# A change to a kernel

A Trainium2 kernel in raw Bass. Each change is traced through the code before it is run; then its result is given, and at the end why.

## The inputs

From the reference program:

~~~python
kernel_name = 'mk_seq_postln_d2_jaxref_r4_39dff5'
~~~

The reference program's inputs, by name, type and shape:

~~~text
L0_attn_x: float32 [2, 2048, 256]
L0_attn_wq: float32 [256, 256]
L0_attn_wk: float32 [64, 256]
L0_attn_wv: float32 [64, 256]
L0_attn_wo: float32 [256, 256]
L0_ffn_router_w: float32 [256, 8]
L0_ffn_router_b: float32 [8]
L0_ffn_w_c_fc: float32 [8, 256, 1024]
L0_ffn_b_c_fc: float32 [8, 1, 1024]
L0_ffn_w_gate: float32 [8, 256, 1024]
L0_ffn_b_gate: float32 [8, 1, 1024]
L0_ffn_w_c_proj: float32 [8, 1024, 256]
L0_ffn_b_c_proj: float32 [8, 1, 256]
L1_attn_wq: float32 [256, 256]
L1_attn_w_down: float32 [256, 128]
L1_attn_wk_up: float32 [128, 256]
L1_attn_wv_up: float32 [128, 256]
L1_attn_wo: float32 [256, 256]
L1_ffn_wqkv: float32 [2, 256, 1536]
L1_ffn_q_scale: float32 [2, 64]
L1_ffn_k_scale: float32 [2, 64]
L1_ffn_wo: float32 [2, 512, 256]
L1_ffn_ln_g: float32 [2, 256]
L1_ffn_ln_b: float32 [2, 256]
L1_ffn_w1: float32 [2, 256, 1364]
L1_ffn_b1: float32 [2, 1364]
L1_ffn_w2: float32 [2, 682, 256]
L1_ffn_b2: float32 [2, 256]
~~~

## The kernel

This version passes the check below. Parts that the changes do not touch are left out, as marked.

~~~python
from contextlib import ExitStack
import numpy as np
import concourse.bass as bass
from concourse import mybir
F32 = mybir.dt.float32
F32R = mybir.dt.float32r
BF16 = mybir.dt.bfloat16
U32 = mybir.dt.uint32
ALU = mybir.AluOpType
ACT = mybir.ActivationFunctionType
AX = mybir.AxisListType.X
ds = bass.ds
P = 128
B, S, D = 2, 2048, 256
TOK = B * S
NT = TOK // P
KC = D // P
CH = 512
CPB = S // CH
SUB = CH // P
NH, HD = 16, 16
GRP = 4
NG = NH // GRP
NIT = B * NG
NKV = 4
VW = 2 * HD
# ... lines 27 to 29 left out
class Semaphores:
# ... lines 31 to 36 left out
    def start(self):
        for s, first in self.new:
            if first:
                self.nc.gpsimd.sem_inc(s, first)
# ... lines 41 to 48 left out
def wait_apart(eng, semaphore, value, fence):
    eng.wait_ge(semaphore, value + 1)
    eng.sem_inc(fence, 1)
def layer0_projections(nc, sem, xT, wqT, wkT, wvT, qh, ql, kh, kl, vs):
    NKD = NKV * HD
    STORES = 2 * KC + 2 + SUB
    with ExitStack() as ctx:
        sb = lambda n, s, t: ctx.enter_context(nc.sbuf_tensor("A_" + n, s, t))
# ... lines 57 to 65 left out
        bank = [ctx.enter_context(nc.psum_tensor(f"A_b{i}", [P, CH], F32)) for i in range(8)]
# ... lines 67 to 69 left out
        fence = sem("A_fence")
        mm_done, hi_done, lo_done, ones_set = sem("A_mm"), sem("A_hi"), sem("A_lo"), sem("A_ones")
# ... lines 72 to 75 left out
        def _(pool):
            for w, src in ((wq, wqT), (wk, wkT), (wv, wvT)):
                pool.dma_start(w[:], src.rearrange("(kc p) n -> p kc n", p=P)).then_inc(w_in, 16)
            with pool.Fori(0, TOK // CH // 2) as pair:
                for u in range(2):
                    wait_apart(pool, x_used, pair * 2 + u + 1, fence)
                    pool.dma_start(x[:, u], xT_v[:, :, ds(pair * (2 * CH) + u * CH, CH)]).then_inc(x_in[u], 16)
        @block.tensor
        def _(pe):
            pe.sem_inc(x_used, 2)
            pe.wait_ge(w_in, 48)
            with pe.Fori(0, TOK // CH // 2) as pair:
                for u in range(2):
# ... lines 89 to 101 left out
                    last.then_inc(mm_done, 1)
                    pe.drain().then_inc(x_used, 1)
        @block.scalar
        def _(act):
            act.wait_ge(ones_set, 2)
            with act.Fori(0, TOK // CH // 2) as pair:
                for u in range(2):
                    n = pair * 2 + u
                    act.wait_ge(mm_done, n + 2)
# ... lines 111 to 120 left out
        def _(dve):
            dve.sem_inc(banks_used, 2)
# ... lines 123 to 152 left out
def attention(nc, sem, tag, nk, qh, ql, kh, kl, vs, mask_qk, mask_kq, ident_bf, ident, m_rows, ot):
    R = 4 * HD
# ... lines 155 to 169 left out
    with ExitStack() as ctx:
        sb = lambda n, s, t: ctx.enter_context(nc.sbuf_tensor(tag + n, s, t))
# ... lines 172 to 192 left out
        m_out, m_in, fence = sem(tag + "m_out"), sem(tag + "m_in"), sem(tag + "fence")
# ... lines 194 to 201 left out
        def _(pool):
            for dst, src in ((mqk, mask_qk), (mkq, mask_kq), (idb, ident_bf)):
                pool.dma_start(dst[:], src).then_inc(c_in, 16)
            pool.dma_start(idf[:], ident).then_inc(c_in, 16)
            def load(i, s):
                for r, (a, c) in enumerate(((qh, kh), (qh, kl), (ql, kh), (ql, kl))):
# ... lines 208 to 210 left out
                    pool.dma_start(ks[s][r * HD:(r + 1) * HD, :, :].bitcast(F32),
                                   c[ds(i * (nk * HD), nk * HD), :].rearrange("(h e) t -> e h t", e=HD)
                                   ).then_inc(q_in[s], 16)
                pool.dma_start(v[s][:], vs[ds(i * S, S), :].rearrange("(kb p) (h e) -> p kb h e", p=P, e=VW)
# ... lines 215 to 217 left out
            with pool.Fori(0, NIT // 2 - 1) as pair:
                for s in range(2):
                    wait_apart(pool, ld_free, pair * 2 + s + 1, fence)
                    load(pair * 2 + s + 2, s)
        @block.sync
        def _(sp):
# ... lines 224 to 229 left out
            def outs(i):
                for c in range(NC4):
                    sp.wait_ge(o_done, i * NC4 + c + 3)
                    sp.dma_start(ot[ds(i * P, P), c * CH:(c + 1) * CH], o[:, c % 2]).then_inc(o_out[c % 2], 16)
# ... lines 234 to 244 left out
        def _(pe):
            def maxima(i, s, a, z):
                for j in range(a, z):
                    qb, kc, w, heads = pieces[j]
# ... lines 249 to 251 left out
                    for n, h in enumerate(heads):
# ... lines 253 to 261 left out
            def weigh(i, s, t):
# ... lines 263 to 268 left out
                for h in range(GRP):
                    last = pe.matmul(po[qc % 2][VW * h:VW * (h + 1), off:CH], v[s][:, kb, h % nk],
# ... lines 271 to 333 left out
        def _(dve):
            def maxima(i, a, z):
                for j in range(a, z):
                    qb, kc, w, heads = pieces[j]
                    dve.wait_ge(s_max, i * NP + j + 2)
                    dve.tensor_reduce(mpart[:, heads[0]:heads[-1] + 1, qb, kc],
                                      pm[j % 2][:, 0:len(heads) * w].rearrange("p (h k) -> p h k", k=w),
# ... lines 341 to 345 left out
            def m_lo(i):
                dve.wait_ge(mh_done, i + 2)
                dve.scalar_tensor_tensor(mlo[:], pm[0][0:GRP * NQ, 0:P], -1.0, mhi[:].bitcast(F32),
                                         ALU.mult, ALU.subtract).then_inc(ml_done, 1)
# ... lines 350 to 363 left out
            dve.sem_inc(max_done, 2)
            dve.sem_inc(o_done, 1)
            dve.sem_inc(pv_done, 2)
# ... lines 367 to 376 left out
                for s in range(2):
                    step(pair * 2 + s, True)
            step(NIT - 2, True)
            step(NIT - 1, False)
E_, HID_E = 8, 1024
TOPK = 2
CAP = int(1.2 * TOPK * S // E_)
ROWS = B * CAP
class Chain:
    def __init__(self, eng, semaphore, per):
        self.eng, self.sem, self.per, self.n, self.base = eng, semaphore, per, 0, 0
    def start(self, i):
        self.base, self.n = i * self.per, 0
    def link(self, ins):
        self.n += 1
        ins.then_inc(self.sem, 1)
# ... lines 393 to 406 stand in the diff
        xnT = sb("xnT", [P, KC, CH], F32)
        st = sb("st", [P, SUB, 6], F32)
        mv = sb("mv", [P, SUB, 2], F32)
        sd = sb("sd", [P, SUB], F32)
        rs = sb("rs", [P, SUB], F32)
        eps = sb("eps", [P, 1], F32)
        idf = sb("idf", [P, P], F32)
        rw = sb("rw", [P, KC, E_], F32)
        rb = sb("rb", [P, E_], F32)
        pb = [ctx.enter_context(nc.psum_tensor(f"{tag}pb{i}", [P, CH], F32)) for i in range(5)]
        w_in, a_in = sem(tag + "w_in", 0), [sem(f"{tag}a_in{u}", 0) for u in range(2)]
        c_ready, mm_done = sem(tag + "c_ready"), sem(tag + "mm_done")
# ... lines 419 to 425 stand in the diff
        def chunks(eng, body):
            with eng.Fori(0, B) as b:
                with eng.Fori(0, CPB // 2) as pair:
                    for u in range(2):
                        body(b * CPB + pair * 2 + u, b, pair, u)
        @block.gpsimd
        def _(pool):
            pool.dma_start(wo[:], woT.rearrange("(kc p) n -> p kc n", p=P)).then_inc(w_in, 16)
            pool.dma_start(idf[:], ident).then_inc(w_in, 16)
            pool.memset(eps[:], EPS).then_inc(eps_set, 1)
            if router:
                pool.dma_start(rw[:], router[0].rearrange("(kc p) n -> p kc n", p=P)).then_inc(w_in, 16)
                pool.dma_start(rb[:], router[1]).then_inc(w_in, 16)
# ... lines 439 to 459 stand in the diff
                    pe.wait_ge(n_done, n + 2)
                    for c in range(KC):
                        for s in range(SUB):
                            last = pe.transpose(pb[2 + c][:, s * P:(s + 1) * P], xn[:, s, c * P:(c + 1) * P], idf[:])
                    last.then_inc(t_done, 1)
                    pe.wait_ge(xt_done, n + 2)
                    for s in range(SUB):
                        for c in range(KC):
                            last = pe.matmul(pb[4][:, s * E_:(s + 1) * E_], xnT[:, c, s * P:(s + 1) * P], rw[:, c],
                                             start=c == 0, stop=c == KC - 1)
                    last.then_inc(lg_done, 1)
            chunks(pe, body)
        @block.scalar
        def _(act):
            act.wait_ge(eps_set, 2)
            def body(n, b, pair, u):
# ... lines 476 to 481 stand in the diff
                    for c in range(KC):
                        last = act.activation(xnT[:, c], pb[2 + c][:], ACT.Copy)
                    last.then_inc(xt_done, 1)
# ... lines 485 to 499 stand in the diff
                                             X[:, ds(n * SUB + 2 * k, 2), :], ALU.add)
                    ch.link(last)
                for s in range(SUB):
                    last = dve.bn_stats(st[:, s], y[:, s])
                ch.link(last)
                dve.sem_inc(fence, 1)
                for s in range(SUB):
                    last = dve.bn_aggr(mv[:, s], st[:, s])
                last.then_inc(var_done, 1)
                dve.wait_ge(sd_done, n + 2)
                ch.link(dve.reciprocal(rs[:], sd[:]))
                dve.wait_ge(x_copied, n + 1)
                if router:
                    dve.wait_ge(t_done, n + 1)
                if xp is not None:
                    dve.wait_ge(st_done, n * (16 * SUB) + 1)
                for s in range(SUB):
                    last = dve.tensor_scalar(xn[:, s], y[:, s], mv[:, s, 0:1], rs[:, s:s + 1], ALU.subtract, ALU.mult)
                    if s == SUB - 1:
                        last.then_inc(n_done, 1)
                    else:
                        ch.link(last)
                if router:
                    dve.wait_ge(lg_done, n + 2)
                    ch.link(dve.tensor_tensor(router[2][:, ds(n * SUB, SUB), :],
                                              pb[4][:, 0:SUB * E_].rearrange("p (s e) -> p s e", e=E_),
                                              rb[:].unsqueeze(1).to_broadcast([P, SUB, E_]), ALU.add))
                ch.end()
            chunks(dve, body)
# ... lines 529 to 541 stand in the diff
    QT = S // P
    SEQ = NK * QT
    with ExitStack() as ctx:
        sb = lambda n, s, t: ctx.enter_context(nc.sbuf_tensor("D_" + n, s, t))
        m8 = sb("m8", [P, NT, 8], F32)
        i8 = sb("i8", [P, NT, 8], U32)
        ixf = sb("ixf", [P, NK, NT], F32)
        oh = sb("oh", [P, B, NK, QT, E_], F32)
        trs = sb("trs", [P, P], F32)
        on = sb("on", [P, P], F32)
        io = sb("io", [P, E_], F32)
        ca = sb("ca", [P, B, SEQ, E_], F32)
        cb = sb("cb", [P, B, SEQ, E_], F32)
        pos = sb("pos", [P, B, SEQ, E_], F32)
        pf = sb("pf", [P, B, NK, QT], F32)
        base = sb("base", [P, B, NK, QT], F32)
        of = sb("of", [P, B, NK, QT], F32)
        g = sb("g", [P, B, NK, QT], F32)
        dif = sb("dif", [P, NT], F32)
        e2 = sb("e2", [P, NT], F32)
        den = sb("den", [P, NT], F32)
        pc = ctx.enter_context(nc.psum_tensor("D_pc", [P, CH], F32))
        pt = ctx.enter_context(nc.psum_tensor("D_pt", [P, CH], F32))
        c_in, dch, oh_done, cum_done = sem("D_c_in", 0), sem("D_dch"), sem("D_oh"), sem("D_cum")
# ... lines 566 to 569 left out
        def _(sp):
            for dst, src in ((trs, tri), (on, ones), (io, iota8)):
# ... lines 572 to 584 left out
        def _(dve):
            n = [0]
            def link(ins):
                n[0] += 1
                ins.then_inc(dch, 1)
                dve.wait_ge(dch, n[0] + 1)
            dve.wait_ge(c_in, 48)
            for t in range(NT):
                last = dve.max(m8[:, t], LG[:, t])
            link(last)
            for t in range(NT):
                last = dve.max_index(i8[:, t], m8[:, t], LG[:, t])
            link(last)
# ... lines 598 to 600 left out
            link(last)
            for b in range(B):
                for k in range(NK):
                    last = dve.tensor_tensor(
                        oh[:, b, k], io[:].unsqueeze(1).to_broadcast([P, QT, E_]),
                        ixf[:, k, b * QT:(b + 1) * QT].unsqueeze(2).to_broadcast([P, QT, E_]), ALU.is_equal)
            last.then_inc(oh_done, 1)
            dve.wait_ge(cum_done, 2)
            tot = pt[:].rearrange("p (b s e) -> p b s e", b=B, e=E_)
            link(dve.memset(ca[:, :, 0:1], 0.0))
            link(dve.tensor_copy(ca[:, :, 1:SEQ], tot[:, :, 0:SEQ - 1]))
            a, c, step = ca, cb, 1
            while step < SEQ:
                dve.tensor_copy(c[:, :, 0:step], a[:, :, 0:step])
                link(dve.tensor_tensor(c[:, :, step:SEQ], a[:, :, step:SEQ], a[:, :, 0:SEQ - step], ALU.add))
                a, c, step = c, a, step * 2
            link(dve.tensor_tensor(pos[:], pc[:].rearrange("p (b s e) -> p b s e", b=B, e=E_), a[:], ALU.add))
            link(dve.tensor_tensor(c[:], pos[:], oh[:].rearrange("p b k t e -> p b (k t) e"), ALU.mult))
            link(dve.tensor_reduce(pf[:].rearrange("p b k t -> p b (k t)"), c[:], AX, ALU.add))
            for b in range(B):
                for k in range(NK):
                    last = dve.tensor_scalar(base[:, b, k], ixf[:, k, b * QT:(b + 1) * QT], float(ROWS),
                                             float(b * CAP - 1), ALU.mult, ALU.add)
            link(last)
            link(dve.tensor_scalar(of[:], pf[:], float(CAP), float(E_ * ROWS), ALU.is_gt, ALU.mult))
            link(dve.tensor_scalar(g[:], pf[:], float(CAP), None, ALU.min))
            link(dve.tensor_tensor(of[:], of[:], pf[:], ALU.add))
# ... lines 628 to 630 left out
            link(dve.tensor_scalar(den[:], e2[:], 1.0, None, ALU.add))
            link(dve.reciprocal(prob[:, 0], den[:]))
            link(dve.tensor_tensor(prob[:, 1], e2[:], prob[:, 0], ALU.mult))
HT = HID_E // P
XT = -(-ROWS // P)
LAST = ROWS - (XT - 1) * P
def experts(nc, sem, X, slot_s, ein, eout, wfc, bfc, wgate, bgate, wproj, bproj, ident):
    chunks = [(t, min(SUB, XT - t)) for t in range(0, XT, SUB)]
    NCH = len(chunks)
# ... lines 640 to 642 left out
    with ExitStack() as ctx:
        sb = lambda n, s, t: ctx.enter_context(nc.sbuf_tensor("E_" + n, s, t))
# ... lines 645 to 663 left out
        fence = sem("E_fence")
# ... lines 665 to 669 left out
        def _(pool):
            for b in range(B):
                for k in range(TOPK):
                    for q in range(S // P):
                        pool.indirect_dma_start(ein, bass.IndirectOffsetOnAxis(slot_s[:, b, k, q:q + 1], 0),
                                                X[:, b * (S // P) + q], None, bounds_check=E_ * ROWS - 1,
                                                oob_is_err=False).then_inc(sent, 16)
            pool.wait_ge(sent, 16 * B * TOPK * (S // P))
            def load(e, s):
# ... lines 679 to 687 left out
                pool.dma_start(bp[:, s], bproj[ds(e, 1), :].to_broadcast([P, D])).then_inc(e_in[s], 16)
            with pool.Fori(0, E_ // 2) as pair:
                for s in range(2):
                    wait_apart(pool, e_used, pair * 2 + s + 1, fence)
                    load(pair * 2 + s, s)
        def every(eng, body):
            with eng.Fori(0, E_ // 2) as pair:
                for s in range(2):
                    e = pair * 2 + s
                    for c, (t, k) in enumerate(chunks):
                        body(pair, e, s, c, t, k, width(t, k), e * NCH + c, (s * NCH + c) % 2)
        @block.tensor
        def _(pe):
            pe.sem_inc(e_used, 2)
            pe.wait_ge(c_in, 16)
            def body(pair, e, s, c, t, k, w, q, par):
# ... lines 704 to 728 left out
                if c == NCH - 1:
                    pe.wait_ge(o_done, q + 2)
                    pe.sem_inc(e_used, 1)
# ... lines 732 to 737 left out
            def body(pair, e, s, c, t, k, w, q, par):
                act.wait_ge(t_done, q + 2)
                for h in range(KC):
                    last = act.activation(xT[:, par, h, 0:w], pT[h][:, 0:w], ACT.Copy)
                last.then_inc(xt_done, 1)
                for ht in range(HT):
                    act.wait_ge(hg_done, q * HT + ht + 2)
                    act.activation(hs[:, ht % 2, 0:w], pH[ht % 2][:, 0:w], ACT.Identity, bias=bf[:, s, ht:ht + 1]
                                   ).then_inc(hs_done, 1)
                    if ht == 0:
                        act.wait_ge(o_mm, q + 1)
                    else:
                        silu(q, ht - 1, w)
                silu(q, HT - 1, w)
            every(act, body)
        @block.vector
        def _(dve):
            dve.sem_inc(z_done, 2)
            dve.sem_inc(a_done, 2)
            def body(pair, e, s, c, t, k, w, q, par):
                for ht in range(HT):
                    dve.wait_ge(hs_done, q * HT + ht + 2)
                    dve.wait_ge(a_done, q * HT + ht + 2)
                    dve.scalar_tensor_tensor(z[:, ht % 2, 0:w], pG[ht % 2][:, 0:w], bg[:, s, ht:ht + 1],
                                             hs[:, ht % 2, 0:w], ALU.add, ALU.mult).then_inc(z_done, 1)
                dve.wait_ge(o_mm, q + 2)
                dve.wait_ge(o_out, e * (16 * (NCH + 1)) + 16 * c + 1)
                for j in range(k):
                    r = min(P, ROWS - (t + j) * P)
                    last = dve.tensor_tensor(ob[0:r, j], pO[j // 2][0:r, j % 2 * D:(j % 2 + 1) * D], bp[0:r, s], ALU.add)
                last.then_inc(o_done, 1)
            every(dve, body)
        @block.sync
        def _(sp):
            sp.dma_start(idf[:], ident).then_inc(c_in, 16)
            def body(pair, e, s, c, t, k, w, q, par):
                sp.wait_ge(o_done, q + 2)
                rows = e * ROWS + t * P
                whole = k if w == k * P else k - 1
                sp.dma_start(eout[ds(rows, whole * P), :].rearrange("(t p) c -> p t c", p=P), ob[:, 0:whole]
                             ).then_inc(o_out, 16)
                if whole < k:
                    sp.dma_start(eout[ds(rows + whole * P, LAST), :], ob[0:LAST, whole]).then_inc(o_out, 16)
            every(sp, body)
            sp.wait_ge(o_out, 16 * (NCH + 1) * E_ + 1)
def combine_and_project(nc, sem, X, eout, slot_g, prob, cos, sin, wq, wqs, wdown, wk, wks, wv, ident,
# ... lines 784 to 786 left out
    RJ = 2 * KC
    PER = 1 + (SUB - 1) + 2 * RJ + 3
    STORES = 2 * RJ + SUB
    with ExitStack() as ctx:
        sb = lambda n, s, t: ctx.enter_context(nc.sbuf_tensor("F_" + n, s, t))
        Y = sb("Y", [P, NT, TOPK, D], F32)
        y = sb("y", [P, SUB, D], F32)
        xn = sb("xn", [P, SUB, D], F32)
# ... lines 795 to 800 left out
        eps = sb("eps", [P, 1], F32)
# ... lines 802 to 806 left out
        si = sb("si", [P, S], F32)
# ... lines 808 to 813 left out
        pb = [ctx.enter_context(nc.psum_tensor(f"F_pb{i}", [P, CH], F32)) for i in range(8)]
        c_in, got, eps_set = sem("F_c_in", 0), sem("F_got", 0), sem("F_eps")
        var_done, sd_done, n_done, x_copied = sem("F_var"), sem("F_sd"), sem("F_n"), sem("F_xc")
        t_done, xt_done, l_done, lat_done = sem("F_t"), sem("F_xt"), sem("F_l"), sem("F_lat")
        r_mm, r_read, r_done, hi_done, lo_done = sem("F_rmm"), sem("F_rr"), sem("F_r"), sem("F_hi"), sem("F_lo")
        v_mm, v_done, stored, dch, fence = sem("F_vmm"), sem("F_v"), sem("F_st"), sem("F_dch"), sem("F_fence")
        sem.start()
        block = ctx.enter_context(nc.Block())
        def chunks(eng, body):
            with eng.Fori(0, B) as b:
                with eng.Fori(0, CPB) as c:
                    body(b * CPB + c, b, c)
        @block.gpsimd
        def _(pool):
            pool.memset(eps[:], EPS).then_inc(eps_set, 1)
            pool.memset(v[:], 1.0).then_inc(eps_set, 1)
# ... lines 830 to 836 left out
        def _(pe):
            pe.wait_ge(c_in, 16 * 9)
            def body(n, b, c):
                pe.wait_ge(n_done, n + 2)
# ... lines 841 to 869 left out
        def _(act):
            act.wait_ge(eps_set, 3)
            def body(n, b, c):
                act.wait_ge(var_done, n + 2)
                act.activation(sd[:], mv[:, :, 1], ACT.Sqrt, bias=eps[:]).then_inc(sd_done, 1)
                act.wait_ge(n_done, n + 2)
                act.activation(X[:, ds(n * SUB, SUB), :], xn[:], ACT.Copy).then_inc(x_copied, 1)
# ... lines 877 to 882 left out
                act.activation(lat[:], pb[2][0:LAT], ACT.Copy).then_inc(lat_done, 1)
# ... lines 884 to 894 left out
        def _(dve):
            ch = Chain(dve, dch, 2 * SUB + 2 + SUB - 1 + RJ - 1)
            dve.wait_ge(c_in, 16 * 9)
            dve.wait_ge(got, 16 * NT * TOPK)
            dve.sem_inc(r_read, 2)
            def body(n, b, c):
# ... lines 901 to 915 left out
                dve.sem_inc(fence, 1)
                for s in range(SUB):
                    last = dve.bn_aggr(mv[:, s], st[:, s])
                last.then_inc(var_done, 1)
# ... lines 920 to 923 left out
                for s in range(SUB):
                    last = dve.tensor_scalar(xn[:, s], y[:, s], mv[:, s, 0:1], rs[:, s:s + 1], ALU.subtract, ALU.mult)
                    if s == SUB - 1:
                        last.then_inc(n_done, 1)
# ... lines 928 to 947 left out
        def _(sp):
            sp.dma_start(idf[:], ident).then_inc(c_in, 16)
# ... lines 950 to 955 left out
            sp.dma_start(si[:], sin).then_inc(c_in, 16)
            vs_v = vs.rearrange("(bb g t) e -> bb t g e", bb=B, g=NG)
            def body(n, b, c):
                sp.wait_ge(lo_done, n + 2)
                for j in range(RJ):
                    for dst, src in (((qh, hi), (ql, lo)) if j < KC else ((kh, hi), (kl, lo))):
                        sp.dma_start(dst[ds(b * D + j % KC * P, P), ds(c * CH, CH)], src[:, j].bitcast(F32)
                                     ).then_inc(stored, 16)
                sp.wait_ge(v_done, n + 2)
                for s in range(SUB):
                    sp.dma_start(vs_v[ds(b, 1), ds(c * CH + s * P, P)].rearrange("o t g e -> (o t) g e"),
                                 v[:, s]).then_inc(stored, 16)
            chunks(sp, body)
            sp.wait_ge(stored, 16 * STORES * (TOK // CH) + 1)
LH, LD = 8, 64
# ... lines 971 to 976 left out
PADS = S + 1
# ... lines 978 to 984 left out
def local_projections(nc, sem, tag, xp, wqkv, tab, scales, ident, qT, kT, ve):
    W2 = 2 * INNER
    NB = 2 * LH
    with ExitStack() as ctx:
        sb = lambda n, s, t: ctx.enter_context(nc.sbuf_tensor(tag + n, s, t))
# ... lines 990 to 995 left out
        R = sb("R", [P, 2, WIN, LD], F32)
# ... lines 997 to 1013 left out
        v_done, stored, dch = sem(tag + "v"), [sem(f"{tag}st{u}") for u in range(2)], sem(tag + "dch")
# ... lines 1015 to 1023 left out
        def _(sp):
            sp.dma_start(w[:], wqkv.rearrange("(kc p) n -> p kc n", p=P)).then_inc(c_in, 16)
            sp.dma_start(tb[:], tab.rearrange("(k w p) d -> p k w d", p=P, w=WIN)).then_inc(c_in, 16)
            sp.dma_start(sc[:].rearrange("p k d -> p (k d)"), scales.to_broadcast([P, 2 * LD])).then_inc(c_in, 16)
            sp.dma_start(idf[:], ident).then_inc(c_in, 16)
            def body(m, b, pair):
                for u in range(2):
                    sp.wait_ge(t_done, m * 2 + u + 1)
                    row = b * PADS + pair * (2 * P) + u * P
                    sp.dma_start(h[:, u, 0:P], xp[ds(row + 1, P), 0:P]).then_inc(h_in[u], 16)
                    sp.dma_start(h[:, u, P:D], xp[ds(row, P), P:D]).then_inc(h_in[u], 16)
                for u in range(2):
                    sp.wait_ge(ev_done, m * 2 + u + 2)
                    col = P + pair * (2 * P) + u * P
                    sp.dma_start(qT[ds(b * INNER, INNER), ds(pair * (2 * P) + u * P, P)].rearrange(
                        "(g p) t -> p g t", p=P), tT[:, u, 0]).then_inc(stored[u], 16)
                    sp.dma_start(kT[ds(b * INNER, INNER), ds(col, P)].rearrange("(g p) t -> p g t", p=P), tT[:, u, 1]
                                 ).then_inc(stored[u], 16)
                    sp.dma_start(ve[ds(b * PADW + col, P), :], v[:, u].rearrange("p h e -> p (h e)")
                                 ).then_inc(stored[u], 16)
# ... lines 1044 to 1077 left out
            def body(m, b, pair):
                for u in range(2):
                    act.wait_ge(t_done, m * 2 + u + 2)
                    act.activation(hT[:, u].rearrange("p k t -> p (k t)"), ph[u][:, 0:D], ACT.Copy).then_inc(ht_done, 1)
                for u in range(2):
                    act.wait_ge(qk_mm, m * 2 + u + 2)
                    act.activation(sq[:, u], pqk[u][:].rearrange("p j c -> p (j c)"), ACT.Square).then_inc(sq_done, 1)
                    act.wait_ge(ss_done, m * 2 + u + 2)
                    act.activation(nr[:, u], ss[:, u], ACT.Sqrt).then_inc(nr_done, 1)
                    act.wait_ge(v_mm, m * 2 + u + 2)
                    act.wait_ge(stored[u], m * (16 * NST) + 1)
                    act.activation(v[:, u, :, 0:LD], pv[u][:].rearrange("p (h e) -> p h e", e=LD), ACT.Copy
                                   ).then_inc(v_done, 1)
                for u in range(2):
                    act.wait_ge(qt_done, m * 2 + u + 2)
                    act.activation(tT[:, u].rearrange("p j g t -> p j (g t)"), pqk[u][:], ACT.Copy).then_inc(ev_done, 1)
# ... lines 1094 to 1097 left out
            def body(m, b, pair):
                for u in range(2):
                    pool.wait_ge(qn_done, m * 2 + u + 2)
                    H = LD // 2
                    for a, z in ((0, H), (H, 0)):
                        last = pool.tensor_tensor(
                            t2[:, u, :, :, a:a + H], qn[:, u, :, :, z:z + H],
                            R[:, :, ds(pair * 2 + u, 1), a:a + H].to_broadcast([P, 2, LH, H]), ALU.mult)
                    last.then_inc(t2_done, 1)
            pairs(pool, body)
        @block.vector
        def _(dve):
# ... lines 1110 to 1119 left out
            ch = Chain(dve, dch, 6)
            def body(m, b, pair):
                ch.start(m)
                for u in range(2):
                    dve.wait_ge(sq_done, m * 2 + u + 2)
                    dve.tensor_reduce(ss[:, u], sq[:, u].rearrange("p (n e) -> p n e", e=LD), AX, ALU.add
                                      ).then_inc(ss_done, 1)
                    dve.wait_ge(nr_done, m * 2 + u + 2)
                    ch.link(dve.tensor_scalar(nr[:, u], nr[:, u], 1e-12, None, ALU.max))
                    ch.link(dve.reciprocal(rn[:, u], nr[:, u]))
                    dve.wait_ge(t2_done, m * 2 + u + 1)
                    dve.tensor_tensor(qn[:, u].rearrange("p j h e -> p (j h) e"),
                                      pqk[u][:].rearrange("p j (h e) -> p (j h) e", e=LD),
                                      rn[:, u].unsqueeze(2).to_broadcast([P, NB, LD]), ALU.mult).then_inc(qn_done, 1)
                    dve.wait_ge(qn_done, m * 2 + u + 2)
                    dve.wait_ge(qt_done, m * 2 + 1)
                    ch.link(dve.tensor_tensor(t1[:, u], qn[:, u],
                                              A[:, :, ds(pair * 2 + u, 1), :].to_broadcast([P, 2, LH, LD]), ALU.mult))
                    dve.wait_ge(t2_done, m * 2 + u + 2)
                    dve.tensor_tensor(t1[:, u], t1[:, u], t2[:, u], ALU.add).then_inc(r_done, 1)
            pairs(dve, body)
def local_attention(nc, sem, tag, qT, kT, ve, wo, masks, ident_bf, ident, X, xp):
# ... lines 1142 to 1144 left out
    with ExitStack() as ctx:
        sb = lambda n, s, t: ctx.enter_context(nc.sbuf_tensor(tag + n, s, t))
# ... lines 1147 to 1154 left out
        cx = sb("cx", [P, LH, LD], F32)
        cT = sb("cT", [P, PAIRS, P], F32)
        xn = sb("xn", [P, 2, D], F32)
# ... lines 1158 to 1166 left out
        t_done, te_done, o_mm, cx_done = sem(tag + "t"), [sem(f"{tag}te{i}") for i in range(2)], sem(tag + "omm"), sem(tag + "cx")
        ct_mm, ct_done, w_mm, x_done = sem(tag + "ctm"), sem(tag + "ct"), sem(tag + "wmm"), sem(tag + "x")
        fence = sem(tag + "fence")
        x_out, xc, dch = [sem(f"{tag}xo{u}") for u in range(2)], sem(tag + "xc"), sem(tag + "dch")
# ... lines 1171 to 1180 left out
        def _(pool):
# ... lines 1182 to 1184 left out
            def body(n, b, win, m, u):
                wait_apart(pool, used, n + 1, fence)
                pool.dma_start(q[:, u], qT[ds(b * INNER, INNER), ds(win * P, P)].rearrange("(g p) t -> p g t", p=P)
                               ).then_inc(in_[u], 16)
                pool.dma_start(k[:, u], kT[ds(b * INNER, INNER), ds(win * P, 2 * P)].rearrange(
                    "(g p) t -> p g t", p=P)).then_inc(in_[u], 16)
                pool.dma_start(v[:, u], ve[ds(b * PADW + win * P, 2 * P), :].rearrange("(s p) e -> p s e", p=P)
                               ).then_inc(in_[u], 16)
            tiles(pool, body)
        @block.tensor
        def _(pe):
            pe.sem_inc(used, 2)
# ... lines 1197 to 1244 left out
        def _(act):
# ... lines 1246 to 1251 left out
            def both(n, m, u, nxt):
# ... lines 1253 to 1261 left out
                act.activation(X[:, ds(n, 1), :], xn[:, u:u + 1], ACT.Copy).then_inc(xc, 1)
            skewed(act, lambda n, m: exps(0, 0), both)
        @block.vector
        def _(dve):
            ch = Chain(dve, dch, 1)
            def maxima(n, u):
# ... lines 1268 to 1270 left out
                dve.tensor_scalar(nm[:, u], mx[:, u], -8.0, None, ALU.mult).then_inc(nm_done, 1)
# ... lines 1272 to 1296 left out
        def _(sp):
            def body(n, b, win, m, u):
                sp.wait_ge(x_done, n + 2)
                sp.dma_start(xp[ds(b * PADS + win * P + 1, P), :], xn[:, u]).then_inc(x_out[u], 16)
# ... lines 1301 to 1303 left out
def gated_unit(nc, sem, tag, xp, lng, lnb, w1, b1a, b1g, w2, b2, ident, X, xp_out, xp_first, out):
    NCK = TOK // CH
    final = out is not None
    with ExitStack() as ctx:
        sb = lambda n, s, t: ctx.enter_context(nc.sbuf_tensor(tag + n, s, t))
# ... lines 1309 to 1331 left out
        eps = sb("eps", [P, 1], F32)
# ... lines 1333 to 1338 left out
        var, sdd, n_done, t_done = sem(tag + "var"), sem(tag + "sdd"), sem(tag + "n"), sem(tag + "t")
        xt_done, ag_mm, gl_done, hid_done = sem(tag + "xt"), sem(tag + "ag"), sem(tag + "gl"), sem(tag + "hid")
        o_mm, y_done, x_done, xc = sem(tag + "omm"), sem(tag + "y"), sem(tag + "x"), sem(tag + "xc")
        var2, sdd2, eps_set = sem(tag + "var2"), sem(tag + "sdd2"), sem(tag + "eps")
        fence = sem(tag + "fence")
        dch, och, x_out = sem(tag + "dch"), sem(tag + "och"), [sem(f"{tag}xo{u}") for u in range(2)]
# ... lines 1345 to 1355 left out
        def chunks(eng, body):
            with eng.Fori(0, B) as b:
                with eng.Fori(0, CPB // 2) as pair:
                    for u in range(2):
                        body(b * CPB + pair * 2 + u, b, pair * 2 + u, b * (CPB // 2) + pair, u)
# ... lines 1361 to 1363 left out
        def _(pool):
            pool.memset(eps[:], EPS).then_inc(eps_set, 1)
# ... lines 1366 to 1370 left out
            def body(n, b, c, m, u):
                wait_apart(pool, n_done, n, fence)
                row = b * PADS + c * CH
                pool.dma_start(h[:, u, :, 0:P], xp[ds(row + 1, CH), 0:P].rearrange("(s p) c -> p s c", p=P)
                               ).then_inc(h_in[u], 16)
                pool.dma_start(h[:, u, :, P:D], xp[ds(row, CH), P:D].rearrange("(s p) c -> p s c", p=P)
                               ).then_inc(h_in[u], 16)
                if final:
                    wait_apart(pool, x_free, n + 1, fence)
                    pool.dma_start(x0[:, u], xp_first[ds(row + 1, CH), :].rearrange("(s p) c -> p s c", p=P)
                                   ).then_inc(x0_in[u], 16)
            chunks(pool, body)
        @block.tensor
        def _(pe):
            pe.wait_ge(c_in, 16 * NC_IN)
            def turn(n):
                pe.wait_ge(n_done, n + 3)
# ... lines 1388 to 1392 left out
            def body(n, m, u, nxt):
                pe.wait_ge(xt_done, n + 2)
                for j in range(FT):
                    pe.wait_ge(hid_done, n * FT + j + 2)
                    r = rows(j)
                    for bank, off in ((pG, HIDF), (pA, 0)):
                        for kc in range(KC):
                            last = pe.matmul(bank[j % 2][0:r, :], W1[:, kc, off + j * P:off + j * P + r], hT[:, u, kc],
                                             start=kc == 0, stop=kc == KC - 1)
                    last.then_inc(ag_mm, 1)
                if nxt:
                    turn(n + 1)
                pe.wait_ge(hid_done, (n + 1) * FT + 3)
                pe.wait_ge(y_done, n + 1)
                for s in range(SUB):
                    for j in range(FT):
                        r = rows(j)
                        last = pe.matmul(pO[s // 2][:, s % 2 * D:(s % 2 + 1) * D], hid[0:r, j, s * P:(s + 1) * P],
                                         W2[0:r, j], start=j == 0, stop=j == FT - 1)
                last.then_inc(o_mm, 1)
            skewed(pe, turn, body)
        @block.scalar
        def _(act):
            act.wait_ge(c_in, 16 * NC_IN)
            act.wait_ge(eps_set, 2)
            def norm(n, u):
                act.wait_ge(var, n + 2)
                act.activation(sd[:], mv[:, :, 1], ACT.Sqrt, bias=eps[:]).then_inc(sdd, 1)
# ... lines 1421 to 1425 left out
            def body(n, m, u, nxt):
                for j in range(FT):
                    r = rows(j)
                    act.wait_ge(ag_mm, n * FT + j + 2)
                    act.wait_ge(hid_done, n * FT + j + 2)
                    act.activation(gl[0:r, j % 2], pG[j % 2][0:r, :], ACT.Gelu, bias=bg[0:r, j:j + 1]
                                   ).then_inc(gl_done, 1)
                if nxt:
                    norm(n + 1, 1 - u)
                if final:
                    act.wait_ge(var2, n + 2)
                    act.activation(sd2[:], mv2[:, :, 1], ACT.Sqrt, bias=eps[:]).then_inc(sdd2, 1)
                else:
                    act.wait_ge(x_done, n + 2)
                    act.activation(X[:, ds(n * SUB, SUB), :], y2[:, u], ACT.Copy).then_inc(xc, 1)
            skewed(act, lambda n: norm(0, 0), body)
        @block.vector
        def _(dve):
            NL, OL = 2, (4 if final else 0)
            cn, co = Chain(dve, dch, NL), Chain(dve, och, OL)
            dve.wait_ge(c_in, 16 * NC_IN)
            dve.sem_inc(n_done, 1)
            if final:
                dve.sem_inc(x_free, 2)
            dve.sem_inc(hid_done, 2)
            def norm(n, m, u):
# ... lines 1452 to 1455 left out
                cn.link(last)
                dve.sem_inc(fence, 1)
# ... lines 1458 to 1461 left out
                cn.link(dve.reciprocal(rs[:], sd[:]))
                dve.wait_ge(t_done, n + 1)
                for s in range(SUB):
                    last = dve.tensor_scalar(hn[:, s], h[:, u, s], mv[:, s, 0:1], rs[:, s:s + 1], ALU.subtract, ALU.mult)
                last.then_inc(n_done, 1)
                cn.end()
            def body(n, m, u, nxt):
                for j in range(FT):
# ... lines 1470 to 1473 left out
                    dve.scalar_tensor_tensor(hid[0:r, j], pA[j % 2][0:r, :], ba[0:r, j:j + 1], gl[0:r, j % 2],
                                             ALU.add, ALU.mult).then_inc(hid_done, 1)
# ... lines 1476 to 1479 left out
                for k in range(2):
                    last = dve.tensor_tensor(y[:, 2 * k:2 * k + 2], pO[k][:].rearrange("p (s c) -> p s c", c=D),
                                             bb[:].unsqueeze(1).to_broadcast([P, 2, D]), ALU.add)
# ... lines 1483 to 1485 left out
                if final:
                    co.link(dve.tensor_tensor(y[:], y[:], X[:, ds(n * SUB, SUB), :], ALU.add))
                    dve.wait_ge(x0_in[u], m * 16 + 16)
                    co.link(dve.tensor_tensor(y[:], y[:], x0[:, u], ALU.add))
                    for s in range(SUB):
                        last = dve.bn_stats(st2[:, s], y[:, s])
                    co.link(last)
                    dve.sem_inc(fence, 1)
# ... lines 1494 to 1497 left out
                    co.link(dve.reciprocal(rs2[:], sd2[:]))
                    for s in range(SUB):
                        last = dve.tensor_scalar(y2[:, u, s], y[:, s], mv2[:, s, 0:1], rs2[:, s:s + 1], ALU.subtract,
                                                 ALU.mult)
                    last.then_inc(x_done, 1)
                    dve.drain().then_inc(x_free, 1)
                else:
                    dve.wait_ge(xc, n + 1)
                    dve.tensor_tensor(y2[:, u], y[:], X[:, ds(n * SUB, SUB), :], ALU.add).then_inc(x_done, 1)
# ... lines 1507 to 1511 left out
        def _(sp):
            def body(n, b, c, m, u):
                sp.wait_ge(x_done, n + 2)
                if final:
                    dst = out[ds(n * CH, CH), :]
                else:
                    dst = xp_out[ds(b * PADS + c * CH + 1, CH), :]
                sp.dma_start(dst.rearrange("(s p) c -> p s c", p=P), y2[:, u]).then_inc(x_out[u], 16)
            chunks(sp, body)
            for u in range(2):
                sp.wait_ge(x_out[u], 16 * (NCK // 2) + 1)
def clear_buffers(nc, sem, ein, xps, kT, ve):
    WIDTH = E_ * ROWS * D // P
    CUT = 8
    with ExitStack() as ctx:
# ... lines 1527 to 1534 left out
        def _(sp):
            sp.wait_ge(zeroed, 2)
            flat = ein.rearrange("r c -> (r c)").rearrange("(p w) -> p w", p=P)
            n = 0
            for i in range(CUT):
                sp.dma_start(flat[:, i * (WIDTH // CUT):(i + 1) * (WIDTH // CUT)], z[:]).then_inc(cleared, 16)
                n += 1
            for b in range(B):
                for xp in xps:
                    sp.dma_start(xp[b * PADS:b * PADS + 1, :], z[0:1, 0:D]).then_inc(cleared, 16)
                    n += 1
                sp.dma_start(ve[b * PADW:b * PADW + P, :], z[:, 0:LH * VE]).then_inc(cleared, 16)
                sp.dma_start(kT[b * INNER:(b + 1) * INNER, 0:P].rearrange("(g p) t -> p g t", p=P),
                             z[:, 0:PAIRS * P].rearrange("p (g t) -> p g t", g=PAIRS)).then_inc(cleared, 16)
                n += 2
            sp.wait_ge(cleared, 16 * n + 1)
def build(nc, d, out):
    with ExitStack() as ctx:
# ... lines 1553 to 1558 stand in the diff
        slot_g = keep("slot_g", [P, B, TOPK, S // P], U32)
        prob = keep("prob", [P, TOPK, NT])
        ein, eout = scratch("ein", (E_ * ROWS, D)), scratch("eout", (E_ * ROWS, D))
        xp = [scratch(f"xp{i}", (B * PADS, D)) for i in range(3)]
        lqT, lkT = scratch("lqT", (B * INNER, S)), scratch("lkT", (B * INNER, PADW))
        lve = scratch("lve", (B * PADW, LH * VE))
        m_rows = scratch("m_rows", (2, GRP * S))
        ot = scratch("ot", (NIT * P, S))
        clear_buffers(nc, sem, ein, xp, lkT, lve)
        qh, ql = scratch("qh0", (B * D, S)), scratch("ql0", (B * D, S))
        kh, kl = scratch("kh0", (B * NKV * HD, S)), scratch("kl0", (B * NKV * HD, S))
# ... lines 1570 to 1576 stand in the diff
                d["ident"])
        qh1, ql1 = scratch("qh1", (B * D, S)), scratch("ql1", (B * D, S))
        kh1, kl1 = scratch("kh1", (B * D, S)), scratch("kl1", (B * D, S))
        vs1 = scratch("vs1", (NIT * S, GRP * VW))
        combine_and_project(nc, sem, X, eout, slot_g, prob, d["rope_cos"], d["rope_sin"], d["a1_wq"], d["a1_wqs"],
                            d["a1_wd"], d["a1_wk"], d["a1_wks"], d["a1_wv"], d["ident"], qh1, ql1, kh1, kl1, vs1)
# ... lines 1583 to 1589 stand in the diff
                              d[f"l{l}_scales"], d["ident"], lqT, lkT, lve)
            local_attention(nc, sem, f"J{l}_", lqT, lkT, lve, d[f"l{l}_wo"], d["windows"], d["ident_bf"], d["ident"],
                            X, xp[1])
            gated_unit(nc, sem, f"K{l}_", xp[1], d[f"l{l}_lng"], d[f"l{l}_lnb"], d[f"l{l}_w1"], d[f"l{l}_b1a"],
                       d[f"l{l}_b1g"], d[f"l{l}_w2"], d[f"l{l}_b2"], d["ident"], X, xp[2] if l == 0 else None,
                       xp[0], out if l else None)
def shape_constants():
    c = {}
    i = np.arange(P)
    c["ident"] = np.eye(P, dtype=np.float32)
    c["ones"] = np.ones((P, P), np.float32)
    c["tri"] = (i[:, None] <= i[None, :]).astype(np.float32)
    c["iota8"] = np.tile(np.arange(E_, dtype=np.float32), (P, 1))
    page = i // PAGE
    bf = mybir.dt.np(BF16)
    c["ident_bf"] = np.eye(P).astype(bf)
    causal = np.where(i[None, :] > i[:, None], NEG, 0.0)
# ... lines 1607 to 1609 left out
    before = np.where(i[None, :] < i[:, None], NEG, 0.0)
    c["windows"] = np.concatenate([np.concatenate([before if t % WIN else np.full((P, P), NEG), causal], 1)
                                   for t in range(NT)]).astype(bf)
    inv = 1.0 / 10000.0 ** (np.arange(0, HD, 2, dtype=np.float32) / HD)
    ang = np.outer(np.arange(S, dtype=np.float32), inv)
    pair = i % HD // 2
# ... lines 1616 to 1619 left out
    freq = np.arange(S, dtype=np.float32)[:, None] * (1.0 / 10000.0 ** (half / LD)).astype(np.float32)[None, :]
    freq = np.concatenate([freq, freq], -1)
    base = (half + np.float32(0.4 * LD)) / np.float32(1.4 * LD)
    power = (np.arange(S, dtype=np.float32) - S // 2) / np.float32(P // 2)
# ... lines 1624 to 1629 left out
def laid_out(v):
# ... lines 1631 to 1635 left out
    cols = lambda w: w.reshape(-1, P).T
    d["router_w"] = a["L0_ffn_router_w"]
    d["router_b"] = np.broadcast_to(a["L0_ffn_router_b"], (P, E_))
# ... lines 1639 to 1648 left out
    d["a1_wd"], d["a1_wv"], d["a1_wo"] = a["L1_attn_w_down"], a["L1_attn_wv_up"], a["L1_attn_wo"]
    for l in range(2):
# ... lines 1651 to 1653 left out
        d[f"l{l}_lng"], d[f"l{l}_lnb"] = cols(g("ln_g")), cols(g("ln_b"))
        b1 = np.zeros((2, FT * P), np.float32)
        b1[:, :HIDF] = g("b1").reshape(2, HIDF)
        d[f"l{l}_b1a"], d[f"l{l}_b1g"] = cols(b1[0]), cols(b1[1])
        d[f"l{l}_b2"] = g("b2").reshape(1, D)
    return d
def kernel(**inputs):
# ... lines 1661 to 1669 left out
    return r.results[0]["out_0"].reshape(B, S, D)
~~~

## The check

Each version is built for the chip and then run in the instruction-level simulator with its race detector on. The run must end, and the outputs must be finite and agree with the reference within bounds. A version can fail by a data race, a semaphore race, a deadlock, NaN or inf, wrong values, a read of memory that it has not written, or a refusal by the build. The simulator fills memory that was never written with NaN and refuses most reads of bytes that still belong to an earlier tile. The race detector takes semaphore waits and drains, with what follows from them, as order. Queue order serves between TensorE's matmuls and transposes, except in the row-tile case below; on another engine it does not order a compute instruction's write after an earlier compute instruction's read, whatever the distance. It also counts as data races, when nothing orders them, two engines on one PSUM bank and 32-partition quadrant, reads included; two matmuls from different row tiles of one tiling mode into one bank and quadrant; and two Pool instructions in which different Q7 cores both read or both write the same 16 partitions, the cores being counted from each operand's start partition. A wait on an engine's compute instruction covers its earlier compute instructions. Most reads of SBUF or PSUM bytes last written under another tensor's name are refused, padding included.

## Change 1, to the kernel above

~~~diff
--- before.py
+++ after.py
@@ -393,14 +393,14 @@
         self.eng.wait_ge(self.sem, self.base + self.n + 1)
     def end(self):
         assert self.n == self.per, self.n
-def attention_output(nc, sem, tag, ot, woT, x_src, X, ident, router, xp):
-    NLN = 2 + 1 + 2 + SUB
+def attention_output(nc, sem, tag, ot, woT, x_src, X, ident, router, xp, inverse):
     with ExitStack() as ctx:
         sb = lambda n, s, t: ctx.enter_context(nc.sbuf_tensor(tag + n, s, t))
         num = sb("num", [P, 2, KC, CH], F32)
         den = sb("den", [P, 2, KC, CH], F32)
-        rec = sb("rec", [P, KC, CH], F32)
-        cx = sb("cx", [P, KC, CH], F32)
+        sums = sb("sums", [P, CH], F32)
+        inv = sb("inv", [P, CH], F32)
+        cx = sb("cx", [P, 2, KC, CH], F32)
         wo = sb("wo", [P, KC, D], F32)
         y = sb("y", [P, SUB, D], F32)
         xn = sb("xn", [P, SUB, D], F32)
@@ -419,7 +419,7 @@
         var_done, sd_done, n_done = sem(tag + "var"), sem(tag + "sd"), sem(tag + "n_done")
         t_done, xt_done, lg_done, lg_out = sem(tag + "t"), sem(tag + "xt"), sem(tag + "lg"), sem(tag + "lgo")
         x_copied, st_done, dch, fence = sem(tag + "xc"), sem(tag + "st"), sem(tag + "dch"), sem(tag + "fence")
-        eps_set = sem(tag + "eps")
+        eps_set, sums_in, inv_done, inv_out = sem(tag + "eps"), sem(tag + "si", 0), sem(tag + "id"), sem(tag + "io")
         sem.start()
         block = ctx.enter_context(nc.Block())
         wcount = 2 + (2 if router else 0) + (1 if x_src is not None else 0)
@@ -439,21 +439,18 @@
             if x_src is not None:
                 pool.dma_start(X[:], x_src.rearrange("(t p) c -> p t c", p=P)).then_inc(w_in, 16)
             def body(n, b, pair, u):
-                wait_apart(pool, c_ready, n, fence)
-                for m in range(KC):
-                    o = ot[ds(b * (NH * VW) + m * (NH * VW // KC), NH * VW // KC),
-                           ds(pair * (2 * CH) + u * CH, CH)].rearrange("(h r) t -> h r t", r=VW)
-                    pool.dma_start(num[:, u, m], o[:, 0:HD]).then_inc(a_in[u], 16)
-                    pool.dma_start(den[:, u, m], o[:, HD:VW]).then_inc(a_in[u], 16)
+                wait_apart(pool, a_in[u], b * (CPB // 2 * 64) + pair * 64 + 63, fence)
+                wait_apart(pool, mm_done, n, fence)
+                pool.tensor_tensor(cx[:, u], num[:, u], den[:, u], ALU.mult).then_inc(c_ready, 1)
             chunks(pool, body)
         @block.tensor
         def _(pe):
             pe.wait_ge(w_in, wcount * 16)
             def body(n, b, pair, u):
-                pe.wait_ge(c_ready, n + 3)
+                pe.wait_ge(c_ready, n + 2)
                 for s in range(SUB):
                     for c in range(KC):
-                        last = pe.matmul(pb[s // 2][:, s % 2 * D:(s % 2 + 1) * D], cx[:, c, s * P:(s + 1) * P],
+                        last = pe.matmul(pb[s // 2][:, s % 2 * D:(s % 2 + 1) * D], cx[:, u, c, s * P:(s + 1) * P],
                                          wo[:, c], start=c == 0, stop=c == KC - 1)
                 last.then_inc(mm_done, 1)
                 if router:
@@ -476,6 +473,10 @@
                 act.wait_ge(var_done, n + 2)
                 act.activation(sd[:], mv[:, :, 1], ACT.Sqrt, bias=eps[:]).then_inc(sd_done, 1)
                 act.wait_ge(n_done, n + 2)
+                if xp is not None:
+                    for s in range(SUB):
+                        act.dma_start(xp[ds(b * (S + 1) + pair * (2 * CH) + u * CH + s * P + 1, P), :], xn[:, s]
+                                      ).then_inc(st_done, 16)
                 act.activation(X[:, ds(n * SUB, SUB), :], xn[:], ACT.Copy).then_inc(x_copied, 1)
                 if router:
                     act.wait_ge(t_done, n + 2)
@@ -485,15 +486,12 @@
             chunks(act, body)
         @block.vector
         def _(dve):
-            ch = Chain(dve, dch, 5 + SUB - 1 + (1 if router else 0))
+            ch = Chain(dve, dch, 4 + SUB - 1 + (1 if router else 0))
+            dve.wait_ge(sums_in, 16)
+            dve.reciprocal(inv[:], sums[:]).then_inc(inv_done, 1)
             dve.wait_ge(w_in, wcount * 16)
-            dve.sem_inc(c_ready, 1)
             def body(n, b, pair, u):
                 ch.start(n)
-                dve.wait_ge(a_in[u], b * (CPB // 2 * 64) + pair * 64 + 64)
-                dve.wait_ge(mm_done, n + 1)
-                ch.link(dve.reciprocal(rec[:], den[:, u]))
-                dve.tensor_tensor(cx[:], num[:, u], rec[:], ALU.mult).then_inc(c_ready, 1)
                 dve.wait_ge(mm_done, n + 2)
                 for k in range(2):
                     last = dve.tensor_tensor(y[:, 2 * k:2 * k + 2], pb[k][:].rearrange("p (s c) -> p s c", c=D),
@@ -529,13 +527,22 @@
             dve.wait_ge(x_copied, TOK // CH + 1)
         @block.sync
         def _(sp):
+            def body(n, b, pair, u):
+                sp.wait_ge(c_ready, n)
+                for m in range(KC):
+                    cols = ds(pair * (2 * CH) + u * CH, CH)
+                    o = ot[ds(b * (NH * VW) + m * (NH * VW // KC), NH * VW // KC), cols].rearrange(
+                        "(h r) t -> h r t", r=VW)
+                    sp.dma_start(num[:, u, m], o[:, 0:HD]).then_inc(a_in[u], 16)
+                    sp.dma_start(den[:, u, m], inverse[ds(b * NH + m * (NH // KC), NH // KC), cols].unsqueeze(1)
+                                 .to_broadcast([NH // KC, HD, CH])).then_inc(a_in[u], 16)
+            heads = ot.rearrange("(g r) t -> g r t", r=VW)[:, HD]
+            sp.dma_start(sums[:], heads.rearrange("g (q t) -> g q t", t=CH)).then_inc(sums_in, 16)
+            sp.wait_ge(inv_done, 2)
+            sp.dma_start(inverse.rearrange("g (q t) -> g q t", t=CH), inv[:]).then_inc(inv_out, 16)
+            sp.wait_ge(inv_out, 17)
+            chunks(sp, body)
             if xp is not None:
-                def body(n, b, pair, u):
-                    sp.wait_ge(n_done, n + 2)
-                    for s in range(SUB):
-                        sp.dma_start(xp[ds(b * (S + 1) + pair * (2 * CH) + u * CH + s * P + 1, P), :], xn[:, s]
-                                     ).then_inc(st_done, 16)
-                chunks(sp, body)
                 sp.wait_ge(st_done, 16 * SUB * (TOK // CH) + 1)
 def route(nc, sem, LG, tri, iota8, ones, slot_s, slot_g, prob):
     NK = TOPK
@@ -1553,6 +1560,7 @@
         sem = Semaphores(nc)
         keep = lambda n, s, t=F32: ctx.enter_context(nc.sbuf_tensor(n, s, t))
         scratch = lambda n, s: nc.dram_tensor(n, s, F32).ap()
+        inverse = scratch("inverse", (B * NH, S))
         X = keep("X", [P, NT, D])
         LG = keep("LG", [P, NT, E_])
         slot_s = keep("slot_s", [P, B, TOPK, S // P], U32)
@@ -1570,7 +1578,8 @@
         vs = scratch("vs0", (NIT * S, VW))
         layer0_projections(nc, sem, d["xT"], d["a0_wqT"], d["a0_wkT"], d["a0_wvT"], qh, ql, kh, kl, vs)
         attention(nc, sem, "B_", 1, qh, ql, kh, kl, vs, d["causal"], d["causalT"], d["ident_bf"], d["ident"], m_rows, ot)
-        attention_output(nc, sem, "C_", ot, d["a0_woT"], d["x"], X, d["ident"], (d["router_w"], d["router_b"], LG), None)
+        attention_output(nc, sem, "C_", ot, d["a0_woT"], d["x"], X, d["ident"], (d["router_w"], d["router_b"], LG), None,
+                         inverse)
         sem.clear()
         route(nc, sem, LG, d["tri"], d["iota8"], d["ones"], slot_s, slot_g, prob)
         experts(nc, sem, X, slot_s, ein, eout, d["w_fc"], d["b_fc"], d["w_gate"], d["b_gate"], d["w_proj"], d["b_proj"],
@@ -1583,7 +1592,7 @@
         sem.clear()
         attention(nc, sem, "G_", GRP, qh1, ql1, kh1, kl1, vs1, d["paged"], d["pagedT"], d["ident_bf"], d["ident"],
                   m_rows, ot)
-        attention_output(nc, sem, "H_", ot, d["a1_wo"], None, X, d["ident"], None, xp[0])
+        attention_output(nc, sem, "H_", ot, d["a1_wo"], None, X, d["ident"], None, xp[0], inverse)
         for l in range(2):
             sem.clear()
             local_projections(nc, sem, f"I{l}_", xp[0] if l == 0 else xp[2], d[f"l{l}_wqkv"], d["xpos"],
~~~

### Trace

1. Hunks in order.
 - `attention_output` gains `inverse`. `rec` goes; `sums`, `inv` [P,512] arrive; `cx` grows to two slots.
 - New semaphores `sums_in` (from 0), `inv_done`, `inv_out`.
 - Pool stops loading and multiplies `num[:, u]` by `den[:, u]` into `cx[:, u]`, incrementing `c_ready`.
 - PE waits `c_ready` at n+2 instead of n+3 and reads `cx[:, u]`. It writes `pb[0]` and `pb[1]`.
 - ACT issues the `xp` stores.
 - DVE loses its per-chunk reciprocal and multiply, its `a_in` and `mm_done` n+1 waits, and its extra `c_ready` increment. It makes `inv` once, and the Chain constant goes from 5 to 4.
 - SP forms `inverse` in DRAM and then loads `num` and `den`.
 - `build` creates the `inverse` scratch and passes it to both calls.

2. Does `sums` take the right rows? `ot` has NIT*P = 1024 rows; with r=32, g=32, which is B*NH. `[:, HD]` picks row 16 of each head, giving [32, 2048], then [32, 4, 512] into 128 partitions of `sums`. The old code read rows 16 to 31 as 16 denominators for the 16 numerator rows. One row suffices if those rows are equal. The lines that fill the V ones in layer 0 are left out, but layer 1 has `pool.memset(v[:], 1.0)`, which agrees with equal rows. `inv` returns through the same view, so row g of `inverse` holds head g.

3. Is `inverse` written before it is read? SP stores it, then `sp.wait_ge(inv_out, 17)` with a start value of 1 waits for the full 16. DVE waits `sums_in` 16 before the reciprocal, and SP waits `inv_done` 2 before the store. The cycle SP, DVE, SP has no loop back. Reads use rows b*16 + m*8 for 8 rows, at most row 31. The broadcast source is [8, 16, 512] for 128 partitions of `den`, the same element count as `num`. A DMA source may repeat, as the Trainium skill's DMA page states. This closes.

4. Load slots. SP waits `c_ready` >= n, with `c_ready` starting at 1. Chunks 0 and 1 pass at once. Chunk 2 needs 2, which is Pool's multiply of chunk 0, the last reader of slot 0. Chunk 7 needs 7, the multiply of chunk 5. Four DMAs give 64 per chunk on `a_in[u]`. Pool's wait is value+1: 64 for chunk 0, 128 for chunk 2 (pair 1), and 192 for chunk 4 (b=1, pair 0). No later load of the same slot can be in flight before that wait, so the count has one meaning.

5. `cx` slots. Pool waits `mm_done` >= n+1. For n=0 that is the start value 1; for n=1 it is matmul 0; for n=7 it is matmul 6. Slot u was last read by matmul n-2, so the write is safe. PE's wait n+2 is 2 for n=0, which is multiply 0. The operands are SBUF fp32, legal for GpSimd, and start on partition 0.

6. Chain count on DVE. `ch.link(last)` after the `X[...]` line sits inside the `for k` body, so it counts 2; `bn_stats` is 1, the reciprocal of `sd` is 1, the normalise loop 3, and the router 1. That is 4 + SUB - 1 + router, matching the new constant.

7. ACT stores. ACT waits `n_done` n+2, issues four stores of `xn`, and copies `xn`. DVE overwrites `xn` only after `x_copied` n+1 and `st_done` n*64+1, so both readers are covered. SP's final wait is 16*4*8+1, which also matches.

8. PSUM banks `pb[0]` and `pb[1]`. What keeps matmul n from overwriting them while DVE still adds chunk n-1 into `y`? In the old code DVE itself incremented `c_ready` for chunk n, after the linked `y` adds of chunk n-1, so PE's wait covered those reads. That increment now comes from Pool. Pool's waits for chunk n are `a_in[u]` and `mm_done` n+1, neither of which DVE raises.

9. With router (call C_): PE, after matmul n-1, waits `n_done` for chunk n-1 before the transposes. DVE raises `n_done` after its linked `y` adds, so matmul n, later on PE's queue, follows those reads. `pb[4]` is likewise safe: its next writes follow the next `n_done`, after DVE's linked router read. C_ closes.

10. Without router (call H_): the `n_done` wait sits under `if router:`, so PE's body is only `pe.wait_ge(c_ready, n + 2)`, the matmuls, and `mm_done`. Take n=1. Matmul 0 completes and `mm_done` becomes 2. That satisfies both DVE's `dve.wait_ge(mm_done, n + 2)` for chunk 0 and Pool's wait for chunk 1. Pool multiplies chunk 1, `c_ready` becomes 3, and PE starts writing `pb[0]`. DVE's reads of `pb[0]` and `pb[1]` for chunk 0 hang off the same `mm_done` value with nothing joining the two branches.

11. Is there another path from DVE to PE in H_? SP's loads depend on `c_ready`, from Pool. ACT raises `sd_done`, `x_copied` and `st_done`, waited on by DVE, with SP waiting on `st_done` only after all loads. `fence` is only incremented in the printed lines. `inv_done` fires once, before chunk 0. No path exists. Pool's multiply of 1024 elements may take longer than DVE's two adds on chunk 0, but duration is not an order; Pool and PE can later run ahead while DVE waits on the square root and on `st_done`.

12. Space: the buffers change by about +4 KiB per partition, far from any limit on the printed sizes.

13. Ranking: C_ is ordered throughout. In H_ the PE write of `pb[0]`/`pb[1]` against DVE's read of the previous chunk is unordered on every schedule, in the same bank and quadrants. The Trainium skill's PSUM page asks for a semaphore guard by bank and quadrant there. If the timing slips, wrong values would follow, but the detector should report the missing order first. The forecast is a data race in the second `attention_output`.

Verdict before the run: it fails with a data race (chance of passing: 4 in 100).

### Result

The version failed with a data race.

~~~text
PsumBankConflict: PSUM bank conflict (core 0): PE WRITE(H_pb0) and the earlier DVE READ(H_pb0) both use PSUM bank 0, partitions 0-31, and nothing orders them: the earlier instruction is DVE instruction #3171 and engine PE is only synchronized with DVE instructions through #3170.
Prior Instruction I-20322 : DVE TensorTensor out=[dt.float32@H_y_set:[[1024, 128], [1, 512]]] in=[dt.float32@H_pb0_set:[[512, 128], [1, 512]], dt.float32@X_set:R[DVE_tmp_20329][[8192, 128], [1, 512]]] op=AluOpType.add  update:S[H_dch]++1
Current Instruction I-20171 :  PE Matmult wait:S[H_c_ready]>=R[PE_tmp_20168] out=[dt.float32@H_pb0_set:[[512, 128], [1, 256]]] in=[dt.float32@H_wo_set:[[512, 128], [1, 256]], dt.float32@H_cx_set+1024:[[2048, 128], [1, 128]]] start_tensor_calc=True stop_tensor_calc=False tile_size=(128, 128) tile_position=(0, 0) 
~~~

## Trying a fix

Step 10 found it: in `H_`, PE's write of `H_pb0` waits only on `H_c_ready`, while DVE add #3171 reads that bank; PE is synchronized through #3170. PE must wait for chunk n-1's adds. `n_done` already follows them, so count n+1 suffices.

~~~diff
--- before.py
+++ after.py
@@ -449,4 +449,5 @@
             def body(n, b, pair, u):
                 pe.wait_ge(c_ready, n + 2)
+                pe.wait_ge(n_done, n + 1)
                 for s in range(SUB):
                     for c in range(KC):
~~~

`n_done` starts at 1, so chunk 0 passes; each later chunk waits for the previous normalisation, which follows both linked adds, so `pb[0]` and `pb[1]` are covered. That normalisation needs only earlier matmuls, ACT's square root and older stores, so no cycle forms. DVE alone raises `n_done`, and `C_` already has this order. The normalise loop's links and the `k` adds' links together cover reuse of `y`. The remaining risk is a fault later in `H_` that the first one hid, which seems small. Chance of passing: 91 in 100.

The patched version passed the check.

The run confirms the order and the repaired count; the patched version was not run on a chip. The patch cures the fault and keeps the change whole. `n_done` comes later than the adds require, so matmul n in `H_` gives up overlap with DVE's statistics and normalisation of chunk n-1. The forecast's "needs only earlier matmuls" list is short: DVE also waits on `x_copied`, for older copies, so still no cycle.

## Why change 1 failed

Two engines on one PSUM bank and quadrant need an order; that is the check's rule. In the passing kernel DVE itself raised `c_ready`, after the previous chunk's linked adds, so PE's wait covered those reads. The Trainium skill's PSUM page says the chip neither arbitrates nor stalls: an overlap raises `PSUM_COLLISION`, and reads mostly return wrong data. A chip is exposed whenever the two overlap.

The trace in hindsight. The forecast was right. Steps 8 and 10 decided it: `c_ready` moved from DVE to Pool, and the `n_done` wait is "under `if router:`". Step 9's clearing of `C_` agrees with the message naming `H_pb0`.

Step 12's "the buffers change by about +4 KiB per partition" holds on a recount. Removed are `rec` 4 KiB and the old `cx` 4 KiB; added are `sums` 2, `inv` 2 and the new `cx` 8, so 12 minus 8 gives 4 KiB. Step 2 leaned on left-out layer 0 lines for equal denominator rows; the patched version's pass supports it.

To carry over. When a semaphore increment moves from one engine to another, list the earlier reads and writes the old engine's order covered, including PSUM reads before the next matmul, and check each configuration, with and without the router, for a wait that still covers them.
